# A change to a kernel

A Trainium2 kernel in raw Bass. Each change is traced through the code before it is run; then its result is given, and at the end why.

## The inputs

From the reference program:

~~~python
kernel_name = 'mk_perceiver_d2_seqx_r2_81bd69'
~~~

The reference program's inputs, by name, type and shape:

~~~text
x: float32 [4, 128, 512]
ctx_1024: float32 [4, 2048, 512]
mask_BxS2_bk0: bool [4, 2048]
L0_xattn_Wq: float32 [512, 512]
L0_xattn_bq: float32 [512]
L0_xattn_Wk: float32 [512, 512]
L0_xattn_bk: float32 [512]
L0_xattn_Wv: float32 [512, 512]
L0_xattn_bv: float32 [512]
L0_xattn_Wo: float32 [512, 512]
L0_xattn_bo: float32 [512]
L0_attn_mask: bool [1024, 1024]
L0_attn_Wq: float32 [512, 512]
L0_attn_bq: float32 [512]
L0_attn_Wk: float32 [512, 512]
L0_attn_bk: float32 [512]
L0_attn_Wv: float32 [512, 512]
L0_attn_bv: float32 [512]
L0_attn_Wo: float32 [512, 512]
L0_attn_bo: float32 [512]
L0_ffn_clip_x: float32 [1]
L0_ffn_clip_down: float32 [1]
L0_ffn_w_gate: float32 [1408, 512]
L0_ffn_w_up: float32 [1408, 512]
L0_ffn_w_down: float32 [512, 1408]
L1_xattn_ln_x_g: float32 [512]
L1_xattn_ln_x_b: float32 [512]
L1_xattn_ln_l_g: float32 [512]
L1_xattn_ln_l_b: float32 [512]
L1_xattn_Wq: float32 [512, 1024]
L1_xattn_Wkv: float32 [512, 2048]
L1_xattn_Wout: float32 [1024, 512]
L1_xattn_ln_o_g: float32 [512]
L1_xattn_ln_o_b: float32 [512]
L1_attn_W_qkv: float32 [1536, 512]
L1_attn_b_qkv: float32 [1536]
L1_ffn_w1: float32 [512, 2048]
L1_ffn_b1: float32 [2048]
L1_ffn_w2: float32 [2048, 512]
L1_ffn_b2: float32 [512]
~~~

## The kernel

This version passes the check below. Parts that the changes do not touch are left out, as marked.

~~~python
from contextlib import ExitStack
import concourse.bass as bass
from concourse import mybir
P = 128
B = 4
D = 512
KT = D // P
SKV = 2048
CH = 512
NCH = B * SKV // CH
H = 16
F0 = 1408
# ... lines 13 to 15 left out
BANK = 512
EPS = 1e-5
X_SCALE = 16.0
W_SCALE = 64.0
UNSCALE = 1.0 / (X_SCALE * W_SCALE)
# ... lines 21 to 35 left out
def before_last(c, n):
    return c + n < NCH if isinstance(c, int) else True
def batch_of(c):
    return c // (SKV // CH)
# ... lines 40 to 44 left out
    def sem(self, name):
        SPENT.append(self.nc.alloc_semaphore(f"{self.prefix}_{name}"))
        return SPENT[-1]
# ... lines 48 to 52 left out
def layer_norm(nc, g, name, src, z, zT=None, affine=None, loads=()):
    with ExitStack() as ctx:
# ... lines 55 to 60 left out
        with nc.Block() as block:
# ... lines 62 to 65 left out
            def _(dve):
# ... lines 67 to 76 left out
                for b in range(B):
                    nc.vector.tensor_scalar(z[:, b, :], src[:, b, :], mv[:, b, 0:1], rstd[:, b:b + 1],
                                            ALU.subtract, ALU.mult).then_inc(z_done, 1)
# ... lines 80 to 89 left out
            def _(act):
                act.wait_ge(var_done, 1)
                nc.scalar.activation(std[:], veps[:], ACT.Sqrt).then_inc(std_done, 1)
                if zT is not None:
                    for k in (0, 1):
# ... lines 95 to 97 left out
                        else:
                            nc.scalar.activation(zT[:, k, :], g.PS[:, k, :], ACT.Identity,
                                                 bias=affine[1][:, k:k + 1], scale=affine[0][:, k:k + 1])\
# ... lines 101 to 112 left out
    for dst, src, sem in loads:
# ... lines 114 to 136 left out
def add_product(nc, g, name, a, w, bias, loaded):
    with ExitStack() as ctx:
# ... lines 139 to 142 left out
        with nc.Block() as block:
# ... lines 144 to 164 left out
            def _(dve):
# ... lines 166 to 169 left out
                for b in range(B):
                    nc.vector.tensor_tensor(g.x[:, b, :], g.x[:, b, :], bias[:], ALU.add).then_inc(based, 1)
# ... lines 172 to 174 left out
                    nc.vector.tensor_tensor(g.x[:, b, :], g.PS[:, 4 + b, :], g.x[:, b, :], ALU.add)\
                        .then_inc(added, 1)
def context_attention_0(nc, g, d):
    DH, HG, W = D // H, 4, 33
    UNITS = 8
# ... lines 180 to 187 stand in the diff
        acc = m.sb("acc", [P, B, H, W])
        wk_hi, wk_lo = m.sb("wk_hi", [P, KT * D], F16), m.sb("wk_lo", [P, KT * D], F16)
        wv_hi, wv_lo = m.sb("wv_hi", [P, KT * D], F16), m.sb("wv_lo", [P, KT * D], F16)
        wk = [w[:].rearrange("p (k n) -> p k n", k=KT) for w in (wk_hi, wk_lo)]
        wv = [w[:].rearrange("p (k n) -> p k n", k=KT) for w in (wv_hi, wv_lo)]
        cf = [m.sb(f"cf{i}", [P, KT * CH]) for i in range(2)]
        loaded_c = [m.sem("loaded_c0"), m.sem("loaded_c1")]
        qs_in = m.sem("qs_in")
        with ExitStack() as sub:
# ... lines 197 to 206 left out
            layer_norm(nc, g, "a0ln", g.x, z, zT,
# ... lines 208 to 210 left out
                       + [(cf[e][:], d["ctxT"][e], loaded_c[e]) for e in range(2)])
# ... lines 212 to 215 left out
            with nc.Block() as block:
# ... lines 217 to 248 left out
                def _(act):
                    for i, hi in enumerate((wk_hi, wv_hi)):
                        act.wait_ge(w_in[i], 16)
                        nc.scalar.activation(hi[:], w_raw[:, i, :], ACT.Copy, scale=W_SCALE).then_inc(w_hi_done, 1)
                    act.wait_ge(scaled, 1)
                    for f in range(KT):
                        act.wait_ge(product, f + 1)
                        nc.scalar.activation(qf[:, f, :], g.PS[:, f, :], ACT.Identity, bias=bqs[:, f:f + 1],
                                             scale=DH ** -0.5).then_inc(q_done, 1)
# ... lines 258 to 262 left out
                def _(dve):
                    dve.wait_ge(loaded, 48)
                    nc.vector.tensor_scalar(bqs[:], bq[:], DH ** -0.5, None, ALU.mult).then_inc(scaled, 1)
                    for i, (hi, lo) in enumerate(((wk_hi, wk_lo), (wv_hi, wv_lo))):
                        dve.wait_ge(w_hi_done, i + 1)
                        nc.vector.scalar_tensor_tensor(out=lo[:], in0=w_raw[:, i, :], scalar=W_SCALE, in1=hi[:],
                                                       op0=ALU.mult, op1=ALU.subtract).then_inc(w_lo_done, 1)
                    for f in range(KT):
                        dve.wait_ge(hi_done, f + 1)
                        nc.vector.tensor_tensor(q_lo[:, f, :], qf[:, f, :], q_hi[:, f, :], ALU.subtract)\
# ... lines 273 to 276 left out
                    nc.vector.tensor_tensor(cq_lo[:], cq[:], cq_hi[:], ALU.subtract).then_inc(cq_lo_done, 1)
        with ExitStack() as sub:
            s = Memory(nc, sub, "a0c")
            c_hi = [s.sb(f"c_hi{i}", [P, KT, CH], F16) for i in range(2)]
            c_lo = [s.sb(f"c_lo{i}", [P, KT, CH], F16) for i in range(2)]
            k_hi, k_lo = s.sb("k_hi", [P, KT, CH], F16), s.sb("k_lo", [P, KT, CH], F16)
            ks = [s.sb(f"ks{i}", [P, HG, KT, CH], F16) for i in range(2)]
            v_hi = [s.sb(f"v_hi{i}", [P, CH // P, H, W], F16) for i in range(2)]
            v_lo = [s.sb(f"v_lo{i}", [P, CH // P, H, W], F16) for i in range(2)]
            r = s.sb("r", [P, 4, 2 * BANK])
            p_hi, p_lo = s.sb("p_hi", [P, 4, 2 * BANK], F16), s.sb("p_lo", [P, 4, 2 * BANK], F16)
            ones_set, c_hi_done, c_lo_done = s.sem("ones_set"), s.sem("c_hi_done"), s.sem("c_lo_done")
            k_product, v_product = s.sem("k_product"), s.sem("v_product")
            k_hi_done, k_lo_done, ks_in = s.sem("k_hi_done"), s.sem("k_lo_done"), [s.sem("ks_in0"), s.sem("ks_in1")]
# ... lines 291 to 307 stand in the diff
            def bank_pair(u):
                s0 = S0 + 2 * (u % 2)
                return g.PS[:, s0:s0 + 2, :].rearrange("p a n -> p (a n)")
            with nc.Block() as block:
                @block.sync
                def _(sp):
                    def stack_keys(c):
                        e = c % 2
                        if c >= 2:
                            sp.wait_ge(scores, UNITS * (c - 1))
# ... lines 318 to 327 left out
                    for c in range(1, NCH):
                        if c + 1 < NCH:
                            sp.wait_ge(c_lo_done, KT * c)
                            sp.dma_start(cf[(c + 1) % 2][:], d["ctxT"][c + 1]).then_inc(loaded_c[(c + 1) % 2], 16)
                        stack_keys(c)
                @block.gpsimd
                def _(pool):
                    def context_hi(c, k):
                        e = c % 2
                        pool.wait_ge(loaded_c[e], 16 * (c // 2 + 1))
                        if c >= 2:
                            pool.wait_ge(v_product, 4 * (c - 1))
                        nc.gpsimd.tensor_scalar(c_hi[e][:, k, :], cf[e][:, k * CH:(k + 1) * CH], X_SCALE, 0.0,
                                                ALU.mult, ALU.add).then_inc(c_hi_done, 1)
                    def p_high(c, u):
                        pool.wait_ge(p_done, UNITS * c + u + 1)
                        if before(c, u, 4):
# ... lines 345 to 354 stand in the diff
                        nc.gpsimd.memset(v_hi[e][:, :, :, W - 1:W], 1.0).then_inc(ones_set, 1)
                        nc.gpsimd.memset(v_lo[e][:, :, :, W - 1:W], 0.0).then_inc(ones_set, 1)
                    pool.wait_ge(ones_set, 4)
                    for e in range(2):
                        nc.gpsimd.memset(ks[e][3 * DH:ROWS, :, :, :], 1.0).then_inc(ones_set, 1)
                    pool.wait_ge(ones_set, 6)
                    for k in range(KT):
                        context_hi(1, k)
# ... lines 363 to 372 stand in the diff
                        act.wait_ge(k_product, KT * c + f + 1)
                        if c >= 1:
                            act.wait_ge(ks_in[(c - 1) % 2], 16 * COPIES * ((c - 1) // 2 + 1))
                        nc.scalar.activation(k_hi[:, f, :], g.PS[:, J0 + f % 2, :], ACT.Copy, scale=UNSCALE)\
                            .then_inc(k_hi_done, 1)
                    def value_hi(c, t):
                        act.wait_ge(v_product, 4 * c + t + 1)
                        if c >= 2:
                            act.wait_ge(outputs, UNITS * (c - 1))
                        nc.scalar.activation(v_hi[c % 2][:, t, :, 0:DH], g.PS[:, J0 + t % 2, :], ACT.Copy,
                                             scale=UNSCALE).then_inc(v_hi_done, 1)
                    def evacuate(c, n):
# ... lines 385 to 391 stand in the diff
                                .then_inc(ln_done, 1)
                        else:
                            act.wait_ge(scores, UNITS * c + u + 1)
                            nc.scalar.activation(r[:, u % 4, :], bank_pair(u), ACT.Relu, scale=-1.0, bias=1.0)\
                                .then_inc(neg_done, 1)
                            act.wait_ge(neg_done, place(c, u, ON_ACT))
                            nc.scalar.activation(r[:, u % 4, :], r[:, u % 4, :], ACT.Ln, bias=1.0)\
                                .then_inc(ln_done, 1)
                        act.wait_ge(ln_done, UNITS * c + u + 1)
                        nc.scalar.activation(r[:, u % 4, :], r[:, u % 4, :], ACT.Exp, scale=-1.0)\
                            .then_inc(exp_done, 1)
                    nc.scalar.preload_act_table_set(LN_EXP_SET)
                    for n in range(8):
                        evacuate(0, n)
                    for c in range(NCH):
                        for u in range(UNITS):
                            if c + 1 < NCH and u >= 1:
                                evacuate(c + 1, u - 1)
                            below_zero(c, u)
                        if c + 1 < NCH:
                            evacuate(c + 1, UNITS - 1)
                @block.vector
                def _(dve):
                    def context_lo(c, k):
                        e = c % 2
                        dve.wait_ge(c_hi_done, KT * c + k + 1)
                        nc.vector.scalar_tensor_tensor(out=c_lo[e][:, k, :], in0=cf[e][:, k * CH:(k + 1) * CH],
                                                       scalar=X_SCALE, in1=c_hi[e][:, k, :],
                                                       op0=ALU.mult, op1=ALU.subtract).then_inc(c_lo_done, 1)
                    def split_lo(c, n):
                        if n < 4:
                            dve.wait_ge(k_hi_done, 4 * c + n + 1)
                            nc.vector.scalar_tensor_tensor(out=k_lo[:, n, :], in0=g.PS[:, J0 + n % 2, :],
                                                           scalar=UNSCALE, in1=k_hi[:, n, :], op0=ALU.mult,
                                                           op1=ALU.subtract).then_inc(k_lo_done, 1)
                        else:
                            t = n - 4
                            dve.wait_ge(v_hi_done, 4 * c + t + 1)
                            nc.vector.scalar_tensor_tensor(
                                out=v_lo[c % 2][:, t, :, 0:DH],
                                in0=g.PS[:, J0 + t % 2, :].rearrange("p (h n) -> p h n", h=H), scalar=UNSCALE,
                                in1=v_hi[c % 2][:, t, :, 0:DH], op0=ALU.mult, op1=ALU.subtract).then_inc(v_lo_done, 1)
                    def below_zero(c, u):
# ... lines 435 to 441 stand in the diff
                        dve.wait_ge(exp_done, UNITS * c + u + 1)
# ... lines 443 to 453 stand in the diff
                            a = acc[:, c // 4, 8 * half:8 * half + 8, :].rearrange("p h n -> p (h n)")
                            nc.vector.tensor_tensor(a, g.PS[:, O0 + half, 0:8 * W], a, ALU.add)\
                                .then_inc(acc_done, 1)
                    for k in range(KT):
# ... lines 458 to 465 stand in the diff
                            if before(c, u, 1):
                                larger(*before(c, u, 1))
                            if c + 1 < NCH and u >= 1:
                                split_lo(c + 1, u - 1)
                            if before(c, u, 2):
# ... lines 471 to 478 stand in the diff
                    p_low(NCH - 1, UNITS - 2)
                    p_low(NCH - 1, UNITS - 1)
                    accumulate(NCH - 1)
                @block.tensor
                def _(pe):
                    def project(c, n):
                        e = c % 2
                        if n == 0:
                            pe.wait_ge(c_lo_done, KT * (c + 1))
# ... lines 488 to 496 left out
                        for i, j in ((0, 0), (0, 1), (1, 0)):
                            for k in range(KT):
                                x = (c_hi, c_lo)[j][e]
# ... lines 500 to 508 left out
                    def score(c, u):
# ... lines 510 to 512 left out
                        if before(c, u, 2):
                            pe.wait_ge(p_done, UNITS * c + u - 1)
# ... lines 515 to 518 left out
                                                  ks[e][0:ROWS, j, f, t * P:(t + 1) * P],
                                                  qs[0:ROWS, j, f, b * P:(b + 1) * P], start=True, stop=True)
                        mm.then_inc(scores, 1)
                    def output(c, u):
                        e, t, half = c % 2, u // 2, u % 2
                        if u == 0:
# ... lines 525 to 531 stand in the diff
                                mm = nc.tensor.matmul(out, p[:, u % 4, h * P:(h + 1) * P],
                                                      v[e][:, t, 8 * half + h, :],
                                                      start=(u < 2 and h == 0 and step == 0),
                                                      stop=(u >= 6 and h == 7 and step == 2),
                                                      skip_group_check=True)
# ... lines 537 to 541 left out
                    for c in range(NCH):
                        for u in range(UNITS):
                            score(c, u)
                            if c + 1 < NCH:
                                project(c + 1, u)
                            if before(c, u, LAG):
                                output(*before(c, u, LAG))
                    for u in range(UNITS - LAG, UNITS):
                        output(NCH - 1, u)
# ... lines 551 to 575 left out
def linear_attention_0(nc, g, d):
    DH, HG, W = D // H, 4, 33
    with ExitStack() as ctx:
# ... lines 579 to 582 left out
        with ExitStack() as sub:
# ... lines 584 to 586 left out
            bias, bv = s.sb("bias", [P, 2, KT]), s.sb("bv", [P, D])
            ex, pos = s.sb("ex", [P, 2 * KT, D]), s.sb("pos", [P, 2 * KT, D])
            w_in = [s.sem(f"w_in{i}") for i in range(3)]
            product, neg_done, exp_done, pos_done, phi_done = s.sem("product"), s.sem("neg_done"), s.sem("exp_done"), s.sem("pos_done"), s.sem("phi_done")
# ... lines 591 to 593 left out
            layer_norm(nc, g, "l0ln", g.x, z, zT,
                       loads=[weights(0, "L0a_wqT"), (bias[:, 0, :], d["L0a_bq"], w_in[0]),
                              weights(1, "L0a_wkT"), (bias[:, 1, :], d["L0a_bk"], w_in[1]),
                              weights(2, "L0a_wvT"), (bv[:], d["L0a_bv"].broadcast_to([P, D]), w_in[2])])
            with nc.Block() as block:
# ... lines 599 to 622 left out
                def _(act):
                    for n in range(2 * KT):
                        act.wait_ge(neg_done, n + 1)
                        nc.scalar.activation(ex[:, n, :], ex[:, n, :], ACT.Exp).then_inc(exp_done, 1)
                @block.vector
                def _(dve):
                    def both_signs(n):
                        y_bias = bias[:, n // KT, n % KT:n % KT + 1]
                        dve.wait_ge(product, n + 1)
                        dve.wait_ge(w_in[n // KT], 32)
                        nc.vector.tensor_scalar(ex[:, n, :], g.PS[:, n, :], y_bias, 0.0, ALU.add, ALU.min)\
                            .then_inc(neg_done, 1)
# ... lines 635 to 661 left out
        with ExitStack() as sub:
# ... lines 663 to 665 left out
            tri_in, scores, masked = s.sem("tri_in"), s.sem("scores"), s.sem("masked")
# ... lines 667 to 669 left out
            with nc.Block() as block:
# ... lines 671 to 676 left out
                def _(pe):
                    def score(n):
# ... lines 679 to 681 left out
                        nc.tensor.matmul(g.PS[:, n % 4, :], k[:, f, b * P:(b + 1) * P], q[:, b, f, :],
                                         start=True, stop=True).then_inc(scores, 1)
# ... lines 684 to 700 left out
                def _(dve):
# ... lines 702 to 716 left out
                    for n in range(B * KT):
                        dve.wait_ge(scores, n + 1)
# ... lines 719 to 728 left out
def quantised_weights(nc, g, d, raw, loaded, q, scales, loads):
    with ExitStack() as ctx:
# ... lines 731 to 737 left out
        before = {"w_gate": 0, "w_up": FT0, "w_down": 2 * FT0}
        with nc.Block() as block:
            @block.sync
            def _(sp):
                sp.wait_ge(int_done, before["w_up"])
# ... lines 743 to 762 left out
            def _(pool):
                for j, name in enumerate(names):
# ... lines 765 to 767 left out
                    for i in range(n):
                        pool.wait_ge(shifted, before[name] + i + 1)
# ... lines 770 to 785 left out
            def _(pe):
                for j, name in enumerate(names):
                    n = tiles[name]
                    o = ints[:].rearrange("p (i n) -> p i n", i=n)
                    for i in range(FT0):
                        pe.wait_ge(int_done, before[name] + (i + 1 if n == FT0 else KT))
# ... lines 792 to 798 left out
def quantised_ffn_0(nc, g, d):
    with ExitStack() as ctx:
# ... lines 801 to 831 left out
        with nc.Block() as block:
# ... lines 833 to 837 left out
            def _(pool):
                nc.gpsimd.memset(ones[:], 1.0).then_inc(ones_set, 1)
                for i in range(2):
# ... lines 841 to 843 left out
                    if i == 0:
                        for n, (hi, lo) in enumerate(g.next_weights):
# ... lines 846 to 852 left out
                            nc.gpsimd.tensor_tensor(lo[:], raw[:, n, :], hi[:], ALU.subtract).then_inc(w_lo_done, 1)
            @block.scalar
            def _(act):
                act.wait_ge(clip_in, 32)
                nc.scalar.activation(cexp[:], clip[:], ACT.Exp, scale=-1.0).then_inc(clip_exp, 1)
# ... lines 858 to 861 left out
                for i in range(FT0):
# ... lines 863 to 865 left out
                    nc.scalar.activation(sil[:, i % 2, :], g.PS[:, i % 4, :], ACT.Silu, scale=sgx[:, i:i + 1])\
                        .then_inc(sil_done, 1)
                for i in range(FT0):
                    act.wait_ge(hc_done, i + 1)
                    nc.scalar.activation(hq[:, i, :], hT[:, i, :], ACT.Copy, bias=-ROUND).then_inc(hq_done, 1)
            @block.vector
            def _(dve):
# ... lines 873 to 891 left out
                for b in range(B):
                    one(nc.vector.tensor_scalar(zt[:, b, :], z[:, b, :], inv[:, 0:1], 127.0, ALU.mult, ALU.min))
                    one(nc.vector.tensor_scalar(zt[:, b, :], zt[:, b, :], -128.0, ROUND, ALU.max, ALU.add))
                    nc.vector.tensor_scalar(zq[:, b, :], zt[:, b, :], ROUND, None, ALU.subtract).then_inc(zq_done, 1)
# ... lines 896 to 965 left out
def context_attention_1(nc, g, d):
    HF, DH, W = 2, 64, 65
    FT = H // HF
    NT = CH // P
    UNITS = 16
# ... lines 971 to 984 left out
    with ExitStack() as ctx:
# ... lines 986 to 988 left out
        x_hi = [m_.sb(f"x_hi{i}", [P, KT, CH], F16) for i in range(2)]
        x_lo = [m_.sb(f"x_lo{i}", [P, KT, CH], F16) for i in range(2)]
        gx, bx, maskc = m_.sb("gx", [P, KT]), m_.sb("bx", [P, KT]), m_.sb("maskc", [P, NCH * NT])
        negones = m_.sb("negones", [P, P], BF16)
        wk, wv = [[w[:].rearrange("p (k n) -> p k n", k=KT) for w in halves] for halves in g.next_weights]
        with ExitStack() as sub:
            s = Memory(nc, sub, "a1q")
            lT, wq, wq_in = s.sb("lT", [P, KT, D]), s.sb("wq", [P, KT, H * DH]), s.sem("wq_in")
            with ExitStack() as sub2:
# ... lines 998 to 1000 left out
                cols, mask8 = s2.sb("cols", [P, 2, KT]), s2.sb("mask8", [P, NCH * NT], U8)
                loaded, made = s2.sem("loaded"), s2.sem("made")
                with nc.Block() as block:
# ... lines 1004 to 1012 left out
                    def _(dve):
                        nc.vector.memset(negones[:], -1.0).then_inc(made, 1)
                        dve.wait_ge(loaded, 80)
                        nc.vector.tensor_scalar(gx[:], cols[:, 0, :], X_SCALE, None, ALU.mult).then_inc(made, 1)
                        nc.vector.tensor_scalar(bx[:], cols[:, 1, :], X_SCALE, None, ALU.mult).then_inc(made, 1)
# ... lines 1018 to 1024 left out
            with nc.Block() as block:
                @block.gpsimd
                def _(pool):
                    nc.gpsimd.memset(q_hi[:], 0.0).then_inc(cleared, 1)
                    nc.gpsimd.memset(q_lo[:], 0.0).then_inc(cleared, 1)
                    nc.gpsimd.tensor_scalar(x_hi[1][:], lT[:], X_SCALE, 0.0, ALU.mult, ALU.add).then_inc(x_hi_done, 1)
# ... lines 1031 to 1039 left out
                def _(act):
                    act.wait_ge(cleared, 2)
                    for f in range(FT):
                        act.wait_ge(product, f + 1)
                        nc.scalar.activation(qf[:, f, :], g.PS[:, f, :], ACT.Copy, scale=DH ** -0.5)\
# ... lines 1045 to 1051 left out
                def _(dve):
                    for f in range(FT):
                        for h in range(HF):
                            r = slice(h * DH, (h + 1) * DH)
                            dve.wait_ge(hi_done, HF * f + h + 1)
                            nc.vector.tensor_tensor(q_lo[r, :, f, h * P:(h + 1) * P],
                                                    qf[r, f, :].rearrange("p (b n) -> p b n", b=B),
                                                    q_hi[r, :, f, h * P:(h + 1) * P], ALU.subtract)\
                                .then_inc(lo_done, 1)
                    dve.wait_ge(x_hi_done, 1)
                    nc.vector.scalar_tensor_tensor(out=x_lo[1][:].rearrange("p k n -> p (k n)"),
                                                   in0=lT[:].rearrange("p k n -> p (k n)"), scalar=X_SCALE,
                                                   in1=x_hi[1][:].rearrange("p k n -> p (k n)"), op0=ALU.mult,
                                                   op1=ALU.subtract).then_inc(x_lo_done, 1)
# ... lines 1066 to 1082 left out
        with ExitStack() as sub:
            s = Memory(nc, sub, "a1c")
            cf = s.sb("cf", [P, NT, D])
            mask8 = [s.sb(f"mask8{i}", [P, CH], U8) for i in range(2)]
            maskr, junk = s.sb("maskr", [P, CH], BF16), s.sb("junk", [P, CH], BF16)
            xf = s.sb("xf", [P, 2, CH])
            k_hi = [s.sb(f"k_hi{i}", [P, FT, CH], F16) for i in range(2)]
            k_lo = [s.sb(f"k_lo{i}", [P, FT, CH], F16) for i in range(2)]
# ... lines 1091 to 1093 left out
            p_hi, p_lo = s.sb("p_hi", [P, 4, BANK], F16), s.sb("p_lo", [P, 4, BANK], F16)
# ... lines 1095 to 1108 left out
            def outputs_of(e, t, gq, n, first, last):
                for h in range(4 * gq, 4 * gq + 4):
                    at = (h % PER_BANK) * W
                    out = g.PS[:, O0 + h // PER_BANK, at:at + W]
                    for step, (p, v) in enumerate(((p_hi, v_hi), (p_lo, v_hi), (p_hi, v_lo))):
# ... lines 1114 to 1121 left out
            with ExitStack() as sub2:
# ... lines 1123 to 1127 left out
                diag_done, scores, exp_done = s2.sem("diag_done"), s2.sem("scores"), s2.sem("exp_done")
                p_hi_done, p_lo_done, outputs, acc_done = (s2.sem("p_hi_done"), s2.sem("p_lo_done"), s2.sem("outputs"),
                                                          s2.sem("acc_done"))
                with nc.Block() as block:
                    @block.sync
                    def _(sp):
                        load(sp, [(cf[:].rearrange("p t n -> p (t n)"), d["ctx"][0], loaded),
                                  (mask8[0][:], d["maskrow"][0].broadcast_to([P, CH]), mask_in[0])])
                    @block.gpsimd
                    def _(pool):
# ... lines 1138 to 1140 left out
                        for n in range(B * GQ):
# ... lines 1142 to 1144 left out
                            nc.gpsimd.tensor_scalar(p_hi[:, n % 4, :], pf[:, n % 2, :], 1.0, 0.0, ALU.mult, ALU.add)\
                                .then_inc(p_hi_done, 1)
                    @block.tensor
                    def _(pe):
# ... lines 1149 to 1168 left out
                        def score(n):
# ... lines 1170 to 1174 left out
                            scores_t(diag[b % 2], 1, lambda q, f: q[:, b, f, :], b, gq, 2 + n % 3)\
                                .then_inc(scores, 1)
                        def output(n):
# ... lines 1178 to 1180 left out
                            pe.wait_ge(p_lo_done, n + 1)
# ... lines 1182 to 1191 left out
                    def _(act):
                        nc.scalar.preload_act_table_set(LN_EXP_SET)
                        for f in range(8):
                            act.wait_ge(k_product, f + 1)
                            nc.scalar.activation(k_hi[1][:, f, :], g.PS[:, f % RING, :], ACT.Copy, scale=UNSCALE)\
                                .then_inc(k_hi_done, 1)
                        for n in range(8):
                            act.wait_ge(v_product, n + 1)
                            nc.scalar.activation(v_hi[1][:, n // 2, 8 * (n % 2):8 * (n % 2) + 8, 0:DH],
                                                 g.PS[:, (8 + n) % RING, :].rearrange("p (h n) -> p h n", h=8),
                                                 ACT.Copy, scale=UNSCALE).then_inc(v_hi_done, 1)
                        for n in range(B * GQ):
                            act.wait_ge(scores, n + 1)
                            if n >= 2:
                                act.wait_ge(p_lo_done, n - 1)
                            nc.scalar.activation(pf[:, n % 2, :], g.PS[:, 2 + n % 3, :], ACT.Exp).then_inc(exp_done, 1)
                    @block.vector
                    def _(dve):
                        for f in range(8):
                            dve.wait_ge(k_hi_done, f + 1)
                            nc.vector.scalar_tensor_tensor(out=k_lo[1][:, f, :], in0=g.PS[:, f % RING, :],
                                                           scalar=UNSCALE, in1=k_hi[1][:, f, :], op0=ALU.mult,
                                                           op1=ALU.subtract).then_inc(k_lo_done, 1)
                        for n in range(8):
                            dve.wait_ge(v_hi_done, n + 1)
                            at = (slice(None), n // 2, slice(8 * (n % 2), 8 * (n % 2) + 8), slice(0, DH))
                            nc.vector.scalar_tensor_tensor(
                                out=v_lo[1][at], in0=g.PS[:, (8 + n) % RING, :].rearrange("p (h n) -> p h n", h=8),
                                scalar=UNSCALE, in1=v_hi[1][at], op0=ALU.mult, op1=ALU.subtract).then_inc(v_lo_done, 1)
                        def new_top(b):
# ... lines 1222 to 1234 left out
                            if b >= 2:
                                dve.wait_ge(scores, GQ * (b - 1))
# ... lines 1237 to 1249 left out
                        for n in range(B * GQ):
                            if n % GQ == 0 and n // GQ + 1 < B:
                                new_top(n // GQ + 1)
                            dve.wait_ge(p_hi_done, n + 1)
                            nc.vector.tensor_tensor(p_lo[:, n % 4, :], pf[:, n % 2, :], p_hi[:, n % 4, :],
                                                    ALU.subtract).then_inc(p_lo_done, 1)
# ... lines 1256 to 1258 left out
            stats_done, aggr_done, var_done, ln_done, y0_done = (s.sem(n) for n in (
# ... lines 1260 to 1267 left out
            scores, exp_done, p_hi_done, p_lo_done = s.sem("scores"), s.sem("exp_done"), s.sem("p_hi_done"), s.sem("p_lo_done")
# ... lines 1269 to 1278 left out
            with nc.Block() as block:
                @block.sync
                def _(sp):
                    def load_context(c, e):
# ... lines 1283 to 1295 left out
                        sp.dma_start(mask8[e][:], row.broadcast_to([P, CH])).then_inc(mask_in[e], 16)
                    whole(load_context, sp)
                @block.gpsimd
                def _(pool):
# ... lines 1300 to 1307 left out
                    def context_hi(c, e, k):
                        pool.wait_ge(x_done, 4 * c + k + 1)
                        if at_least(c, 2):
                            pool.wait_ge(v_product, 8 * (c - 1))
                        gate()
                        nc.gpsimd.tensor_scalar(x_hi[e][:, k, :], xf[:, k % 2, :], 1.0, 0.0, ALU.mult, ALU.add)\
                            .then_inc(x_hi_done, 1)
# ... lines 1315 to 1329 left out
                    def chunk(c, e):
                        for v in range(UNITS):
# ... lines 1332 to 1335 left out
                            nc.gpsimd.tensor_scalar(p_hi[:, v % 4, :], pf[:, v % 2, :], 1.0, 0.0, ALU.mult, ALU.add)\
                                .then_inc(p_hi_done, 1)
# ... lines 1338 to 1345 left out
                def _(act):
                    def context_f32(c, k):
# ... lines 1348 to 1351 left out
                        nc.scalar.activation(xf[:, k % 2, :], g.PS[:, bank, :], ACT.Identity,
                                             bias=bx[:, k:k + 1], scale=gx[:, k:k + 1]).then_inc(x_done, 1)
                    def evacuate(c, e, n):
                        if n < 8:
                            act.wait_ge(k_product, 8 * c + n + 1)
                            if at_least(c, 2):
                                act.wait_ge(scores, UNITS * (c - 1))
                            nc.scalar.activation(k_hi[e][:, n, :], g.PS[:, ring_bank("keys", n), :], ACT.Copy, scale=UNSCALE)\
                                .then_inc(k_hi_done, 1)
                        else:
# ... lines 1362 to 1365 left out
                            nc.scalar.activation(v_hi[e][:, n // 2, 8 * (n % 2):8 * (n % 2) + 8, 0:DH],
                                                 g.PS[:, ring_bank("values", n), :].rearrange("p (h n) -> p h n", h=8),
                                                 ACT.Copy, scale=UNSCALE).then_inc(v_hi_done, 1)
                    def inverse_root(c):
                        act.wait_ge(var_done, c + 1)
                        nc.scalar.activation(lnv[:], veps[:], ACT.Ln).then_inc(ln_done, 1)
                        act.wait_ge(ln_done, c + 1)
                        nc.scalar.activation(y0[:], lnv[:], ACT.Exp, scale=-0.5).then_inc(y0_done, 1)
# ... lines 1374 to 1386 left out
                    def chunk(c, e):
                        for v in range(UNITS):
# ... lines 1389 to 1392 left out
                            act.wait_ge(scores, UNITS * c + v + 1)
                            if at_least(c, 1) or v >= 2:
                                act.wait_ge(p_lo_done, UNITS * c + v - 1)
                            act.sem_inc(act_passed, 1)
                            nc.scalar.activation(pf[:, v % 2, :], g.PS[:, S0 + v % 2, :], ACT.Exp,
                                                 bias=maskc[:, bass.ds(c * NT + v // 4, 1)]).then_inc(exp_done, 1)
# ... lines 1399 to 1406 left out
                def _(dve):
                    def moments(c, t):
# ... lines 1409 to 1412 left out
                        nc.vector.bn_stats(stats[:, t, :], cf[:, t, :]).then_inc(stats_done, 1)
# ... lines 1414 to 1437 left out
                    def context_lo(c, e, k):
                        dve.wait_ge(x_hi_done, 4 * c + k + 1)
                        nc.vector.tensor_tensor(x_lo[e][:, k, :], xf[:, k % 2, :], x_hi[e][:, k, :], ALU.subtract)\
                            .then_inc(x_lo_done, 1)
                    def split_lo(c, e, n):
                        if n < 8:
                            dve.wait_ge(k_hi_done, 8 * c + n + 1)
                            nc.vector.scalar_tensor_tensor(out=k_lo[e][:, n, :], in0=g.PS[:, ring_bank("keys", n), :],
                                                           scalar=UNSCALE, in1=k_hi[e][:, n, :], op0=ALU.mult,
                                                           op1=ALU.subtract).then_inc(k_lo_done, 1)
                        else:
# ... lines 1449 to 1451 left out
                            nc.vector.scalar_tensor_tensor(
                                out=v_lo[e][at],
                                in0=g.PS[:, ring_bank("values", n), :].rearrange("p (h n) -> p h n", h=8),
                                scalar=UNSCALE, in1=v_hi[e][at], op0=ALU.mult, op1=ALU.subtract).then_inc(v_lo_done, 1)
# ... lines 1456 to 1468 left out
                    def new_top(c, e, gq):
# ... lines 1470 to 1479 left out
                        nc.vector.tensor_tensor(drop[:, hs], tb, topb[:, hs], ALU.subtract).then_inc(drop_done, 1)
                        if at_least(c, 2):
                            dve.wait_ge(scores, UNITS * (c - 1))
# ... lines 1483 to 1489 left out
                    def p_low(c, v):
                        dve.wait_ge(p_hi_done, UNITS * c + v + 1)
                        nc.vector.tensor_tensor(p_lo[:, v % 4, :], pf[:, v % 2, :], p_hi[:, v % 4, :], ALU.subtract)\
                            .then_inc(p_lo_done, 1)
# ... lines 1494 to 1554 left out
                def _(pe):
# ... lines 1556 to 1603 left out
                    def score(c, e, v):
# ... lines 1605 to 1609 left out
                        scores_t(diag[e], e, lambda q, f: q[:, bass.ds(batch_of(c), 1), f, :].rearrange("p a n -> p (a n)"),
                                 v // 4, v % 4, S0 + v % 2).then_inc(scores, 1)
                    def output(c, e, v):
# ... lines 1613 to 1616 left out
                        pe.wait_ge(p_lo_done, UNITS * c + v + 1)
# ... lines 1618 to 1688 left out
def self_attention_1(nc, g, d):
    DH, HG, W = D // H, 4, 33
    with ExitStack() as ctx:
        m = Memory(nc, ctx, "s1")
        qT, kd, v = m.sb("qT", [P, KT, D]), m.sb("kd", [P, B, KT, HG * P]), m.sb("v", [P, B, H, W])
        with ExitStack() as sub:
            s = Memory(nc, sub, "s1q")
            z, zT = s.sb("z", [P, B, D]), s.sb("zT", [P, KT, D])
            w, bias = s.sb("w", [P, KT, 3 * D]), s.sb("bias", [P, 3 * D])
# ... lines 1698 to 1714 left out
            def rotate(eng, ops, i, b, parts, turned_done):
# ... lines 1716 to 1719 left out
                if b >= 2:
                    eng.wait_ge(turned_done, 2 * (b - 1))
# ... lines 1722 to 1725 left out
                eng.wait_ge(parts, 4 * (b + 1))
                ops.tensor_tensor(dst[:, :, :, 0], a[:, :, :, 0], t[:, :, :, 0], ALU.subtract).then_inc(turned_done, 1)
# ... lines 1728 to 1790 left out
        with ExitStack() as sub:
# ... lines 1792 to 1795 left out
            scores, top_done, less_done, exp_done = (s.sem(n) for n in ("scores", "top_done", "less_done", "exp_done"))
# ... lines 1797 to 1873 left out
def fixed_point_ffn_1(nc, g, d):
    ONE = 256.0
    with ExitStack() as ctx:
# ... lines 1877 to 1897 left out
        with nc.Block() as block:
# ... lines 1899 to 1924 left out
            def _(act):
                act.wait_ge(based, 3)
                def first(f):
# ... lines 1928 to 1930 left out
                    nc.scalar.activation(u[:, f % R, :], g.PS[:, f % 4, :], ACT.Identity, bias=b1s[:, f:f + 1],
                                         scale=ONE).then_inc(u_done, 1)
# ... lines 1933 to 2111 left out
~~~

## The check

Each version is built for the chip and then run in the instruction-level simulator with its race detector on. The run must end, and the outputs must be finite and agree with the reference within bounds. A version can fail by a data race, a semaphore race, a deadlock, NaN or inf, wrong values, a read of memory that it has not written, or a refusal by the build. The simulator fills memory that was never written with NaN and refuses most reads of bytes that still belong to an earlier tile.

## Change 1, to the kernel above

~~~diff
--- before.py
+++ after.py
@@ -180,8 +180,7 @@
     S0, J0, O0 = 0, 4, 6
     ROWS = 3 * DH + 2
     COPIES = 3 * HG
-    MIN_ON_DVE = (2, 6)
-    LOW_ON_POOL = (3, 7)
+    MIN_ON_DVE = (4,)
     with ExitStack() as ctx:
         m = Memory(nc, ctx, "a0")
         qs = m.sb("qs", [P, HG, KT, D], F16)
@@ -291,17 +290,11 @@
             v_hi_done, v_lo_done = s.sem("v_hi_done"), s.sem("v_lo_done")
             scores, neg_done, ln_done, exp_done = s.sem("scores"), s.sem("neg_done"), s.sem("ln_done"), s.sem("exp_done")
             min_done, p_done, p_hi_done = s.sem("min_done"), s.sem("p_done"), s.sem("p_hi_done")
-            low_v, low_p = s.sem("low_v"), s.sem("low_p")
+            p_lo_done = s.sem("p_lo_done")
             outputs, acc_done = s.sem("outputs"), s.sem("acc_done")
             ON_ACT = [u for u in range(UNITS) if u not in MIN_ON_DVE]
-            LOW_ON_DVE = [u for u in range(UNITS) if u not in LOW_ON_POOL]
             def place(c, u, units):
                 return len(units) * c + len([x for x in units if x <= u])
-            def low_wait(eng, c, u):
-                if u in LOW_ON_POOL:
-                    eng.wait_ge(low_p, place(c, u, LOW_ON_POOL))
-                else:
-                    eng.wait_ge(low_v, place(c, u, LOW_ON_DVE))
             def before(c, u, n):
                 i = UNITS * c + u - n
                 return (i // UNITS, i % UNITS) if i >= 0 else None
@@ -345,10 +338,12 @@
                             pool.wait_ge(outputs, UNITS * c + u - 3)
                         nc.gpsimd.tensor_scalar(p_hi[:, u % 4, :], r[:, u % 4, :], 1.0, 0.0, ALU.mult, ALU.add)\
                             .then_inc(p_hi_done, 1)
-                    def p_low(c, u):
-                        pool.wait_ge(p_hi_done, UNITS * c + u + 1)
-                        nc.gpsimd.tensor_tensor(p_lo[:, u % 4, :], r[:, u % 4, :], p_hi[:, u % 4, :], ALU.subtract)\
-                            .then_inc(low_p, 1)
+                    def context_lo(c, k):
+                        e = c % 2
+                        pool.wait_ge(c_hi_done, KT * c + k + 1)
+                        nc.gpsimd.scalar_tensor_tensor(out=c_lo[e][:, k, :], in0=cf[e][:, k * CH:(k + 1) * CH],
+                                                       scalar=X_SCALE, in1=c_hi[e][:, k, :],
+                                                       op0=ALU.mult, op1=ALU.subtract).then_inc(c_lo_done, 1)
                     for k in range(KT):
                         context_hi(0, k)
                     for e in range(2):
@@ -363,10 +358,14 @@
                     for c in range(NCH):
                         for u in range(UNITS):
                             p_high(c, u)
-                            if u in LOW_ON_POOL:
-                                p_low(c, u)
-                            if c + 2 < NCH and 1 <= u < KT + 1:
-                                context_hi(c + 2, u - 1)
+                            if c == 0 and u < KT:
+                                context_lo(1, u)
+                            if c + 2 < NCH and u % 2 == 1:
+                                context_hi(c + 2, u // 2)
+                            if c + 2 < NCH and u % 2 == 0 and u >= 2:
+                                context_lo(c + 2, u // 2 - 1)
+                        if c + 2 < NCH:
+                            context_lo(c + 2, KT - 1)
                 @block.scalar
                 def _(act):
                     def key_hi(c, f):
@@ -385,7 +384,7 @@
                         key_hi(c, n) if n < 4 else value_hi(c, n - 4)
                     def below_zero(c, u):
                         if before(c, u, 4):
-                            low_wait(act, *before(c, u, 4))
+                            act.wait_ge(p_lo_done, UNITS * c + u - 3)
                         if u in MIN_ON_DVE:
                             act.wait_ge(min_done, place(c, u, MIN_ON_DVE))
                             nc.scalar.activation(r[:, u % 4, :], r[:, u % 4, :], ACT.Ln, scale=-1.0, bias=1.0)\
@@ -435,7 +434,7 @@
                         if u in MIN_ON_DVE:
                             dve.wait_ge(scores, UNITS * c + u + 1)
                             if before(c, u, 4):
-                                low_wait(dve, *before(c, u, 4))
+                                dve.wait_ge(p_lo_done, UNITS * c + u - 3)
                             nc.vector.tensor_scalar(r[:, u % 4, :], bank_pair(u), -1.0, 0.0, ALU.add, ALU.min)\
                                 .then_inc(min_done, 1)
                     def larger(c, u):
@@ -443,11 +442,9 @@
                         nc.vector.tensor_tensor(r[:, u % 4, :], bank_pair(u), r[:, u % 4, :], ALU.max)\
                             .then_inc(p_done, 1)
                     def p_low(c, u):
-                        if u in LOW_ON_POOL:
-                            return
                         dve.wait_ge(p_hi_done, UNITS * c + u + 1)
                         nc.vector.tensor_tensor(p_lo[:, u % 4, :], r[:, u % 4, :], p_hi[:, u % 4, :], ALU.subtract)\
-                            .then_inc(low_v, 1)
+                            .then_inc(p_lo_done, 1)
                     def accumulate(c):
                         for half in range(2):
                             dve.wait_ge(outputs, UNITS * c + 7 + half)
@@ -458,8 +455,6 @@
                         context_lo(0, k)
                     for n in range(8):
                         split_lo(0, n)
-                    for k in range(KT):
-                        context_lo(1, k)
                     for c in range(NCH):
                         for u in range(UNITS):
                             below_zero(c, u)
@@ -471,8 +466,6 @@
                                 p_low(*before(c, u, 2))
                             if u == 2 and c >= 1:
                                 accumulate(c - 1)
-                            if c + 2 < NCH and u >= 4:
-                                context_lo(c + 2, u - 4)
                         if c + 1 < NCH:
                             split_lo(c + 1, UNITS - 1)
                     larger(NCH - 1, UNITS - 1)
@@ -525,7 +518,7 @@
                             pe.wait_ge(v_lo_done, 4 * c + 4)
                         if u < 2 and c >= 1:
                             pe.wait_ge(acc_done, 2 * (c - 1) + half + 1)
-                        low_wait(pe, c, u)
+                        pe.wait_ge(p_lo_done, UNITS * c + u + 1)
                         for h in range(8):
                             out = g.PS[:, O0 + half, h * W:(h + 1) * W]
                             for step, (p, v) in enumerate(((p_hi, v_hi), (p_lo, v_hi), (p_hi, v_lo))):
~~~

### Trace

1. The diff, hunk by hunk.
- Constants: `MIN_ON_DVE` goes from (2, 6) to (4,), and `LOW_ON_POOL` is removed.
- Semaphores: `low_v` and `low_p` give way to one `p_lo_done`. `LOW_ON_DVE` and `low_wait` go. `ON_ACT` now has 7 units.
- Pool functions: `p_low` goes and `context_lo` arrives. It is a `nc.gpsimd.scalar_tensor_tensor` that reads `cf[e]` and `c_hi[e]`, writes `c_lo[e]` and increments `c_lo_done`.
- Pool loop: `context_lo(1, u)` runs in chunk 0 for u < 4. `context_hi(c + 2, ...)` moves to odd u, and `context_lo(c + 2, ...)` to u = 2, 4, 6 and the chunk end.
- ACT `below_zero`: the wait becomes `p_lo_done` at 8c+u-3.
- DVE `below_zero`: the same wait.
- DVE `p_low`: runs for every unit and increments `p_lo_done`.
- DVE prologue: `context_lo(1, k)` is removed.
- DVE loop: `context_lo(c + 2, u - 4)` is removed.
- PE `output`: waits `p_lo_done` at 8c+u+1.

2. `p_lo_done` counts. Every unit now increments once, on the DVE, in unit order: `p_low(*before(c, u, 2))` inside the loop, then the two tail calls. Unit i brings the count to i+1. The reuse waits for unit 8c+u need the unit four earlier, i = 8c+u-4, hence i+1 = 8c+u-3, which matches both rewritten lines. The PE wait 8c+u+1 covers its own unit. For DVE `below_zero(0, 4)` the needed count is 1, from `p_low(0, 0)`, issued at u = 2 on the same queue; nothing circular there.

3. `MIN_ON_DVE = (4,)`. `place(c, 4, MIN_ON_DVE)` is c+1, and one `min_done` increment arrives per chunk. For `ON_ACT` = 0,1,2,3,5,6,7, `place(0, 5, ON_ACT)` = 5, and the ACT has issued five Relu increments by unit 5. The counts agree.

4. Operands of the new Pool instruction. `cf`, `c_hi` and `c_lo` are all `sb` allocations, so the rule against Pool touching PSUM is not in play. Whether GpSimd accepts `scalar_tensor_tensor` is another matter: the Trainium skill describes tensor_tensor work on that engine and does not list this instruction for it or bar it. The printed passing code calls it only through `nc.vector`. This stays an open risk of a build refusal, without evidence for one.

5. Hazards on the moved bytes. `context_lo(c, k)` waits `c_hi_done` at 4c+k+1, which covers its own input across Q7 cores. The reuse of `c_lo[e]` for c >= 2 needs the projections of chunk c-2 finished; `context_hi(c, k)` waited `v_product` at 4(c-1) earlier on the same queue, so the wait precedes. For chunk 1, `c_lo[1]` has no earlier user in this scope. SP refills `cf[(c + 1) % 2]` after `c_lo_done` reaches 4c, which still stands for the last reader of chunk c-1. These accesses are ordered.

6. Does `c_lo_done` have increments from two engines that a wait could confuse? The DVE gives 4 in its prologue with `context_lo(0, k)`; Pool gives the rest. Pool's first comes after `p_high(0, 0)`, which waits `p_done` >= 1. That needs unit 0's score, and the scores need keys projected from chunk 0, whose `project(0, 0)` waits `c_lo_done` >= 4. So the first four are the DVE's. The prologue call of `project(0, n)` is in left-out lines, but DVE `split_lo(0, n)` and ACT `evacuate(0, n)` consume its products.

7. Can PE obtain chunk 1's low parts in time? The PE main loop reads `score(c, u)`, then `project(c + 1, u)` if a next chunk exists. At c = 0, u = 0, it issues `score(0, 0)`, then `project(1, 0)`, where `if n == 0: pe.wait_ge(c_lo_done, KT * (c + 1))` asks for 4 × 2 = 8. Before the change the DVE prologue supplied counts 5 to 8 ahead of the loop, with no dependence on any score. Now Pool supplies them inside the loop.

8. Pool by hand, chunk 0. At u = 0, `p_high(0, 0)` waits `p_done` >= 1. ACT handles unit 0: `below_zero(0, 0)` runs Relu, Ln and Exp after `scores` >= 1. DVE at u = 1 has `below_zero(0, 1)`, which does nothing for a unit outside (4,), then `larger(0, 0)` gives `p_done` = 1. Pool makes p_hi of unit 0 and then `context_lo(1, 0)`: `c_lo_done` = 5. At u = 1, `p_high(0, 1)` waits `pool.wait_ge(p_done, UNITS * c + u + 1)` = 2.

9. Where does `p_done` = 2 come from? `larger(0, 1)` on DVE takes the Exp result of unit 1. ACT's `below_zero(0, 1)` waits `scores` >= 2. That increment belongs to `score(0, 1)`, which stands after `project(1, 0)` on PE. The PE is an in-order queue of waits here: the sequencer stops at `c_lo_done` >= 8 with the value at 5, so `score(0, 1)` is never issued. The count of 8 would need `context_lo(1, 3)`, behind `p_high(0, 3)` and so behind `p_done` = 4.

10. Could another engine break the ring? ACT at u = 1 first runs `evacuate(1, 0)`, whose `key_hi(1, 0)` waits `k_product` >= 5, a product of `project(1, 0)`. DVE at u = 1 goes on to `split_lo(1, 0)`, which waits `k_hi_done` >= 5, from that same ACT step. Both sit behind PE. Pool has no path past `p_high(0, 1)`. No printed DVE line now touches `c_lo_done` beyond the first four. The cycle is PE → Pool → DVE → ACT → PE, and no schedule avoids it.

11. Later trips, for completeness. For c = 0, `context_lo(2, 3)` comes at the chunk end after `p_high(0, 7)`, and `project(2, 0)` is at PE c = 1, u = 0, after `score(0, 7)`. That steady-state placement does not close a ring of this kind; only chunk 1's start-up does.

12. Weighing. The low-part counts and buffer orders come out right. The hang is certain from the printed waits: `c_lo_done` stops at 5 while PE needs 8. An earlier build refusal of the Pool instruction is the only competitor, and nothing supports it. The forecast is a deadlock in chunk 0 at `project(1, 0)`.

Verdict before the run: it deadlocks (chance of passing: 3 in 100).

### Result

The version was refused by the build.

~~~text
ValueError: I-585: Engine Pool is invalid for TensorScalarPtr instruction. Must be DVE. A scalar_tensor_tensor runs only on the Vector engine (DVE), and the compiler refuses the program. Use nc.vector.scalar_tensor_tensor
  line 2015, in program: context_attention_0(nc, g, d)
  line 326, in context_attention_0: @block.gpsimd
  line 362, in _: context_lo(1, u)
  line 344, in context_lo: nc.gpsimd.scalar_tensor_tensor(out=c_lo[e][:, k, :], in0=cf[e][:, k * CH:(k + 1) * CH],
~~~

## Trying a fix

The build rejects Pool's `nc.gpsimd.scalar_tensor_tensor` in the new `context_lo`: only the Vector engine takes it. Step 4 named the call as a risk and dismissed it. The repair must form `X_SCALE * cf - c_hi` from operations the kernel already issues on Pool: a `tensor_scalar` that scales `cf` in place, then a `tensor_tensor` subtraction, with a semaphore between them. Steps 7 to 10 found a second fault behind it: `project(1, 0)` needs `c_lo_done` 8, while Pool stops at 5 before `p_high(0, 1)`. Chunk 1's four calls therefore go before Pool's loop. There they could overtake the DVE's first four increments of the same semaphore and satisfy `project(0, 0)` falsely, so Pool first waits for `KT`. This leaves the work on Pool, as the change intends.

~~~diff
--- before.py
+++ after.py
@@ -291,5 +291,5 @@
             scores, neg_done, ln_done, exp_done = s.sem("scores"), s.sem("neg_done"), s.sem("ln_done"), s.sem("exp_done")
             min_done, p_done, p_hi_done = s.sem("min_done"), s.sem("p_done"), s.sem("p_hi_done")
-            p_lo_done = s.sem("p_lo_done")
+            p_lo_done, c_scaled = s.sem("p_lo_done"), s.sem("c_scaled")
             outputs, acc_done = s.sem("outputs"), s.sem("acc_done")
             ON_ACT = [u for u in range(UNITS) if u not in MIN_ON_DVE]
@@ -341,8 +341,10 @@
                     def context_lo(c, k):
                         e = c % 2
+                        x = cf[e][:, k * CH:(k + 1) * CH]
                         pool.wait_ge(c_hi_done, KT * c + k + 1)
-                        nc.gpsimd.scalar_tensor_tensor(out=c_lo[e][:, k, :], in0=cf[e][:, k * CH:(k + 1) * CH],
-                                                       scalar=X_SCALE, in1=c_hi[e][:, k, :],
-                                                       op0=ALU.mult, op1=ALU.subtract).then_inc(c_lo_done, 1)
+                        nc.gpsimd.tensor_scalar(x, x, X_SCALE, 0.0, ALU.mult, ALU.add).then_inc(c_scaled, 1)
+                        pool.wait_ge(c_scaled, KT * (c - 1) + k + 1)
+                        nc.gpsimd.tensor_tensor(c_lo[e][:, k, :], x, c_hi[e][:, k, :], ALU.subtract)\
+                            .then_inc(c_lo_done, 1)
                     for k in range(KT):
                         context_hi(0, k)
@@ -356,9 +358,10 @@
                     for k in range(KT):
                         context_hi(1, k)
+                    pool.wait_ge(c_lo_done, KT)
+                    for k in range(KT):
+                        context_lo(1, k)
                     for c in range(NCH):
                         for u in range(UNITS):
                             p_high(c, u)
-                            if c == 0 and u < KT:
-                                context_lo(1, u)
                             if c + 2 < NCH and u % 2 == 1:
                                 context_hi(c + 2, u // 2)
~~~

Pool now issues only forms used elsewhere, and chunk 1's low parts need no score. `c_scaled` starts with chunk 1, so its target is `KT * (c - 1) + k + 1`. Scaling by 16 in place is safe after `c_hi_done`, and SP refills `cf` only after `c_lo_done`, which follows the subtraction. The semaphore total returns to that of the passing kernel. The remaining risks are left-out waits and the unprinted `LAG` against `context_lo(c + 2, KT - 1)` at the chunk end; both look small. Chance of passing: 87 in 100.

The patched version passed the check.

The run confirms that the rewritten Pool call builds and that the patched version meets the check; it was not run on a chip. The patch cures the refusal. It gives up interleaving chunk 1's low parts with `p_high` and adds a Pool instruction per slice. The DVE prologue, which made chunk 1's low parts before the change, could take them instead, with the targets of `c_scaled` lowered by `KT`; that was not tried. No run tested the moved calls or the `KT` wait alone. "Dismissed it" fits step 12; step 4 left "an open risk".

## Why change 1 failed

An operation has to be one that the issuing engine's build accepts, whatever the waits around it; the message itself states this rule. Before the change the same fused multiply and subtract was issued through `nc.vector`, which protected it. Splitting it keeps the result, because scaling by 16.0, a power of two, leaves the significand bits as they were.

On a chip. The build refuses this version, so no program exists and nothing reaches a chip.

The trace in hindsight. Step 4 reached the deciding line and left it as "an open risk of a build refusal, without evidence for one". Step 12 then said of it "nothing supports it" and ranked the hang first. Two clues were printed. Step 4 itself noted that the code calls `scalar_tensor_tensor` only through `nc.vector`, and the printed Pool compute code uses `tensor_scalar`, `tensor_tensor` and `memset`. Neither clue states the rule, but a refusal by the build comes before any wait is run, so it deserved more weight in the ranking.

The hang of steps 7 to 10 recounts correctly, but no run reached it. The patched version does not have it: `context_lo(1, k)` stands before Pool's main loop and depends on no score.

To carry over. When a change moves an instruction to another engine, check first that the engine accepts that instruction, since the build refuses before any wait runs; here a `scalar_tensor_tensor` was moved from the DVE to Pool, and the message limits it to the DVE.
